# A change to a kernel

A Trainium2 kernel in raw Bass. Each change is traced through the code before it is run; then its result is given, and at the end why.

## The inputs

From the reference program:

~~~python
kernel_name = 'mk_gnn_resnorm_d2_gnn_r8_f34a00'
~~~

The reference program's inputs, by name, type and shape:

~~~text
x: float32 [3125, 1024]
src: int32 [50000]
dst: int32 [50000]
L0_gnn_W: float32 [1024, 1024]
L0_gnn_att_src: float32 [4, 256]
L0_gnn_att_dst: float32 [4, 256]
L0_gnn_bias: float32 [1024]
L1_gnn_rms_w: float32 [1024]
L1_gnn_W_down: float32 [1024, 256]
L1_gnn_Wl: float32 [256, 256]
L1_gnn_Wr: float32 [256, 256]
L1_gnn_att: float32 [4, 64]
L1_gnn_W_up: float32 [256, 1024]
~~~

## The kernel

This version passes the check below. Parts that the changes do not touch are left out, as marked.

~~~python
import concourse.bass as bass
from concourse import mybir
from contextlib import ExitStack
F32 = mybir.dt.float32
I32 = mybir.dt.int32
BF16 = mybir.dt.bfloat16
ALU = mybir.AluOpType
ACT = mybir.ActivationFunctionType
AX = mybir.AxisListType
P = 128
N, E, D, H, C = 3125, 50000, 1024, 4, 256
HID = 256
# ... lines 13 to 15 left out
NT = -(-N // P)
# ... lines 17 to 20 left out
NC = -(-E // P)
# ... lines 22 to 24 left out
U = 4
LOWT = BF16
WN = 64
NW = -(-N // WN)
NWP = 2 * NT
T = -(-(NC + NW - 1) // (2 * U)) * 2 * U
MISS = 4096.0
TB = T // NB
NG = T // U
NGC = -(-NC // U)
RINGC = 64
GU = 5
NU = NG // GU
# ... lines 38 to 46 left out
PARTS = 3
W9 = 2 * H + 1
# ... lines 49 to 51 left out
def wait(eng, sem, value):
    if not isinstance(value, int) or value > 0:
        eng.wait_ge(sem, value)
class Chain:
    def __init__(self, eng, sem, per=0, base=0):
        self.eng, self.sem, self.per, self.base, self.k = eng, sem, per, base, 0
# ... lines 58 to 64 left out
def pipelined(eng, n, stages, ahead=4, ring=2, unroll=1, stops=()):
    last = n + max(lag for lag, _ in stages)
    first = ahead + -ahead % ring
    body = ring * unroll
    count = max(0, (n - first) // body)
    def turns(v0, v1):
        for v in range(v0, min(v1, last)):
            for lag, f in stages:
                t = v - lag
                if 0 <= t < n:
                    f(t, t % ring, t // ring)
    turns(0, first)
    at, end = first, first + count * body
    for stop, act in [*stops, (end, None)]:
        assert at <= stop <= end and (stop - first) % body == 0
        if stop > at:
            with eng.Fori(0, (stop - at) // body) as i:
                for par in range(body):
                    for lag, f in stages:
                        c = at + par - lag
                        f(body * i + c, c % ring, unroll * i + c // ring)
        at = stop
        if act:
            act()
    turns(end, last)
def bc(ap, shape):
    return ap.to_broadcast(shape)
class StepTiles:
    def __init__(self, eng, dtab, name, steps=U, tiles=NT):
        self.eng, self.dtab, self.steps, self.tiles = eng, dtab, steps, tiles
        self.regs = [eng.alloc_register(f"{name}_d{j}") for j in range(steps)]
    def load(self, g):
        self.eng.reg_load(self.regs, self.dtab[0:1, bass.ds(g * self.steps, self.steps)])
        return [self.eng.snap(r, min_val=0, max_val=self.tiles - 1) for r in self.regs]
# ... lines 99 to 102 left out
    def wait(self, sem, value):
        if isinstance(value, int) and value <= 0:
            return
        self.pool.wait_ge(sem, value)
        self.pool.reg_alu(self.bound, self.bound, self.rows - 1, ALU.min)
    def rows_of(self, out, table, idx):
        return self.pool.indirect_dma_start(out, None, table, bass.IndirectOffsetOnAxis(ap=idx, axis=0),
                                            bounds_check=self.bound, oob_is_err=False)
# ... lines 111 to 115 left out
def order_edges(nc, sem, psum, dst, src, dst_t, src_t, bound, load_weights, arena,
                constants):
    assert KEY_BLOCKS * KEYS == E and ROW * 125 == E
    with ExitStack() as ph:
        def sb(name, shape, dt=F32):
            return ph.enter_context(nc.sbuf_tensor("order_" + name, shape, dt))
# ... lines 122 to 241 left out
def gnn_kernel(nc, x, src, dst, w0, att_s, att_d, bias, rms_w, w_down, wl, wr, att1, w_up, out):
# ... lines 243 to 247 left out
    xp_t = nc.dram_tensor("xp_table", ((NT - 1) * P + WN, D), F32, kind="Internal").ap()
    x1_t = nc.dram_tensor("x1_table", (NP, D), F32, kind="Internal").ap()
    xe_t = nc.dram_tensor("edge_rows", (NG, P, U * XLW), F32, kind="Internal").ap()
    xl_t = nc.dram_tensor("xl_table", (NP, XLW), F32, kind="Internal").ap()
    top = ExitStack()
    def sem(name):
        return top.enter_context(nc.semaphore(name))
# ... lines 255 to 258 left out
    with top:
        def keep(name, shape, dt=F32):
            return top.enter_context(nc.sbuf_tensor(name, shape, dt))
        ident = keep("ident", [P, P])
        iotar = keep("iotar", [P, P])
        pidx = keep("pidx", [P, 1])
        ldst = keep("ldst", [P, T])
        wdst = keep("wdst", [P, T])
        isrc = keep("isrc", [P, T], I32)
        csrc = keep("csrc", [P, T], I32)
        isfirst = keep("isfirst", [P, T])
        tabs = keep("tabs", [P, T], I32)
        dtab, wtab, ctab, tick = tabs[0:1, :], tabs[32:33, :], tabs[64:65, :], tabs[96:97, :]
        rs_f = keep("rs_f", [TB, NB, P], LOWT)
        rs_b = keep("rs_b", [TB, NB, P], LOWT)
        pen = keep("pen", [TB, NB, P], LOWT)
        lead = [keep(f"lead_{d}", [TB, NB, P], LOWT) for d in "fb"]
        any_f = keep("any_f", [H, T])
        any_b = keep("any_b", [H, T])
        w9 = keep("w9", [P, T, W9])
        acc = keep("acc", [P, NT, D])
# ... lines 280 to 289 stand in the diff
        s_xp = sem("p1_xp")
        FIRST_K = 4
        with ExitStack() as ph:
            def sb(name, shape, dt=F32):
                return ph.enter_context(nc.sbuf_tensor(name, shape, dt))
            w9f = w9[:].rearrange("p t n -> p (t n)")
            atts, attd = w9f[:, 0:D], w9f[:, D:2 * D]
            NJ = 4
            junk = w9f[:, 2 * D:2 * D + NJ * C].rearrange("p (j n) -> p j n", j=NJ)
            NPAIR = -(-NT // 2)
            GROUPS, COLS = 4, 32
            QUADS = [range(q, min(q + GROUPS, NPAIR)) for q in range(0, NPAIR, GROUPS)]
            aT = w9f[:, 0:len(QUADS) * 2 * P].rearrange("p (q n) -> p q n", q=len(QUADS))
            W_FIRST = 3
            HALF = 4 * GROUPS
            assert 5 * KEYS + EC <= (NT - 1) * D
# ... lines 306 to 319 left out
            lasti, lastf, lastw = isrc[0:1, 0:NC], wdst[0:1, 0:NC], isfirst[0:1, 0:NC]
            iotc = any_f[0:1, 0:NC]
            ones = any_b[0:1, 0:P]
            iotf = zacc[0:1].rearrange("p t n -> p (t n)")[:, 0:T]
            ioti, ioty, less = tabs[:, 0:NC], csrc[0:1, :], ldst[0:TB, 0:NC]
            wa = nt0[:].rearrange("p t i n -> p (t i n)")[:, 0:2 * KD * COLS].bitcast(F32)\
# ... lines 326 to 329 left out
            assert NPAIR * 2 * P >= 2 * D + NJ * C
# ... lines 331 to 380 left out
            def load_x(sp, pairs):
                for p in pairs:
                    if p == NPAIR - 1:
                        sp.dma_start(acc[0:N_LAST, 2 * p, :], x[p * 2 * P:N, :]).then_inc(s_xi[p], 16)
# ... lines 385 to 388 left out
            def constants(pool):
# ... lines 390 to 392 left out
                nc.gpsimd.memset(acc[:, NT - 1, :], 0.0).then_inc(s_pad, 1)
                nc.gpsimd.memset(ident[:], 0.0).then_inc(s_ident, 1)
# ... lines 395 to 397 left out
                nc.gpsimd.iota(ioti, pattern=[[WN, NC]], base=0, channel_multiplier=0).then_inc(s_iota, 1)
                pool.wait_ge(s_iota, 1)
                nc.gpsimd.tensor_copy(iotc, ioti[0:1, :]).then_inc(s_iota, 1)
                nc.gpsimd.iota(stepi[:], pattern=[[WN * TB, NB]], base=0, channel_multiplier=WN).then_inc(s_iota, 1)
# ... lines 402 to 405 left out
                nc.gpsimd.tensor_copy(iotar[:], ioti[:, 0:P]).then_inc(s_iota, 1)
# ... lines 407 to 413 left out
            order_edges(nc, sem, psum, dst, src, dst_t, src_t, bound, load_weights, acc[:].rearrange("p t n -> p (t n)"),
# ... lines 415 to 440 left out
            with nc.Block() as block:
# ... lines 442 to 486 left out
                def _(act):
                    def evict(t):
                        act.wait_ge(s_tr, t + 1)
                        r = t % 2
                        nc.scalar.activation(acc[:, t, :], psum[:, 2 * r:2 * r + 2].rearrange("p b n -> p (b n)"),
                                             ACT.Copy).then_inc(s_xT, 1)
                    def take_a(q):
                        act.wait_ge(s_am, q + 1)
                        n = min(2 * P, (NT - 2 * GROUPS * q) * P)
                        nc.scalar.activation(aT[:, q, 0:n], psum[:, 4 + 2 * (q % 2), 0:n], ACT.Copy).then_inc(s_ac, 1)
# ... lines 497 to 507 left out
                    nc.scalar.activation(ldst[:], psum[:, 4, 0:T], ACT.Copy).then_inc(s_tq, 1)
                    nc.scalar.activation(wdst[:], psum[:, 7, 0:T], ACT.Copy).then_inc(s_tq, 1)
# ... lines 510 to 513 left out
                def _(pe):
# ... lines 515 to 526 left out
                    def products_a(q):
                        if q == 0:
                            pe.wait_ge(s_wa, 1)
                        tiles = min(2 * QUADS[q][-1] + 2, NT)
                        pe.wait_ge(s_xT, tiles)
# ... lines 532 to 545 left out
                    def sums(i):
# ... lines 547 to 576 left out
                def _(dve):
# ... lines 578 to 620 left out
                    link(nc.vector.scalar_tensor_tensor(out=dneg[:], in0=ci[:], scalar=float(WN), in1=step128[:],
                                                        op0=ALU.mult, op1=ALU.subtract))
                    link(nc.vector.tensor_scalar(di[:], dneg[:], -1.0 / WN, None, ALU.mult))
                    link(nc.vector.tensor_scalar_min(dcl[:], di[:], float(NW - 1)))
# ... lines 625 to 632 left out
                    link(nc.vector.scalar_tensor_tensor(out=toff[:], in0=toff[:], scalar=float(WN), in1=dneg[:],
                                                        op0=ALU.mult, op1=ALU.add))
                    dve.wait_ge(s_cs, 1)
                    nc.vector.tensor_copy(chi[:].rearrange("p q j -> p (q j)"), psum[:, 5, 0:NGC * U])
# ... lines 637 to 645 left out
                    link(nc.vector.scalar_tensor_tensor(out=val, in0=wrow, scalar=float(WN), in1=val,
# ... lines 647 to 660 left out
                    nc.vector.tensor_copy(af[:], bc(lead_f[:, :, P - 1:P], [TB, NB, H]))
                    nc.vector.tensor_copy(ab[:], bc(val[:, :, 0:1], [TB, NB, H])).then_inc(s_lw, 1)
# ... lines 663 to 670 left out
                    link(nc.vector.tensor_copy(nt0[:, :, 0, :], nodes))
                    link(nc.vector.tensor_copy(as0[:, :, 0, :], a_sum))
                    for i in range(1, PARTS):
                        link(nc.vector.tensor_tensor(nodes, nodes, nt0[:, :, i - 1, :], ALU.subtract))
                        link(nc.vector.tensor_tensor(a_sum, a_sum, as0[:, :, i - 1, :], ALU.subtract))
                        link(nc.vector.tensor_copy(nt0[:, :, i, :], nodes))
                        link(nc.vector.tensor_copy(as0[:, :, i, :], a_sum))
                    dve.wait_ge(s_tp, 1)
                    nc.vector.tensor_copy(isrc[:], psum[:, 5, 0:T]).then_inc(s_tq, 1)
                    nc.vector.tensor_copy(isfirst[:], psum[:, 6, 0:T]).then_inc(s_tq, 1)
                    dve.wait_ge(s_tp, 2)
                    nc.vector.tensor_copy(wtab, psum[0:1, 7, 0:T])
                    nc.vector.scalar_tensor_tensor(out=ctab, in0=psum[0:1, 7, 0:T], scalar=-1.0, in1=iotf,
                                                   op0=ALU.mult, op1=ALU.add)
                    nc.vector.tensor_copy(dtab, psum[0:1, 6, 0:T])
        scan = ScanSems(sem)
        s_clr = sem("rows_cleared")
        s_zero = sem("sums_cleared")
        s_r = [[sem(f"p2_r{i}_{j}") for j in range(U)] for i in range(3)]
        s_last_xp = sem("p1_last_xp")
        assert N_LAST <= WN and NT % 2
        rows = w_sb[:].rearrange("p (g j) n -> p g j n", g=2)
        with ExitStack() as ph:
            def sb(name, shape, dt=F32):
                return ph.enter_context(nc.sbuf_tensor(name, shape, dt))
            xp_st = sb("xp_st", [P, 2, D])
            bias_bc = sb("bias_bc", [P, D])
            lt = sb("lt_bc", [P, GU, U, P], BF16)
            onehot_t = sb("onehot_t", [P, 2, U, P], BF16)
            at_dst = sb("at_dst", [P, GU, U, 2 * H])
            esum = sb("esum", [P, 2, U, H])
            low_bc = sb("low_bc", [P, GU, U, P], BF16)
            onehot_low = sb("onehot_low", [P, 2, U, P], BF16)
            onehot_hi = sb("onehot_hi", [P, 2, U, NT])
# ... lines 705 to 708 left out
            v, sv, fw, bw = (acc[0:TB, KEPT + 2 * i:KEPT + 2 * i + 2, :].rearrange("p t (b h e) -> p (t b) h e", b=2, h=H)
                             for i in range(4))
            assert NB == 4 and KEPT + 8 < NU and GU * NU == NG
            s_bias = sem("p1_bias")
            s_xe = sem("p1_xe")
            s_xs = [sem(f"p1_xs{i}") for i in range(2)]
# ... lines 715 to 730 left out
            def pairs(eng, unit):
# ... lines 732 to 736 left out
                for u in range(2 * (PICK_UNITS // 2), NU):
                    unit(u, u % 2, u)
            with nc.Block() as block:
                @block.sync
                def _(sp):
                    sp.dma_start(bias_bc[:], bias.partition_broadcast(P)).then_inc(s_bias, 16)
                    def store_xp(u, s, m):
                        sp.wait_ge(s_xe, u + 1)
                        sp.dma_start(xp_t[bass.ds(u * P, P), :], xp_st[:, s, :]).then_inc(s_xs[s], 16)
                    pipelined(sp, NT - 1, [(0, store_xp)], 2, 2)
                    sp.wait_ge(s_xe, NT)
                    for i in range(2):
                        sp.dma_start(xp_t[(NT - 1) * P:(NT - 1) * P + WN, i * 512:(i + 1) * 512],
                                     xp_st[WN * i:WN * (i + 1), 0, 0:512]).then_inc(s_last_xp, 16)
                @block.scalar
                def _(act):
# ... lines 753 to 771 left out
                    act.wait_ge(s_xp, NU)
# ... lines 773 to 782 left out
                    def take_weights(b):
                        act.wait_ge(scan["t4"], b + 1)
                        nc.scalar.activation(w9[:, b * TB:(b + 1) * TB, 0:H].rearrange("p t h -> p h t"),
                                             psum[:, 4 + 2 * (b % 2), 0:H * TB].rearrange("p (h t) -> p h t", h=H),
                                             ACT.Copy).then_inc(s_wv, 1)
# ... lines 788 to 797 left out
                def _(pe):
                    tiles = StepTiles(pe, dtab, "p1")
# ... lines 800 to 848 left out
                    pe.wait_ge(s_lg, NG)
# ... lines 850 to 895 left out
                def _(dve):
# ... lines 897 to 901 left out
                    def onehots(g, i, s, m):
                        dve.wait_ge(s_lt[i], loaded(i, m))
                        wait(dve, s_pg, g - 1)
                        nc.vector.tensor_scalar(onehot_t[:, s].rearrange("p j e -> p (j e)"),
                                                lt[:, i].rearrange("p j e -> p (j e)"), pidx[:], None,
                                                ALU.is_equal).then_inc(s_ot, 1)
# ... lines 908 to 911 left out
                    def logits(g, i, s):
                        cs = chunks.load(g)
                        dve.wait_ge(s_at, g + 1)
                        dve.wait_ge(s_hd, min(g + 1, NGC) if isinstance(g, int) else g + 1)
# ... lines 916 to 923 left out
                    def compare_sources(q, i, s, m):
                        dve.wait_ge(s_lt[i], loaded(i, m))
                        wait(dve, s_hp, q - 1)
                        nc.vector.tensor_scalar(onehot_low[:, s].rearrange("p j e -> p (j e)"),
                                                low_bc[:, i].rearrange("p j e -> p (j e)"), pidx[:], None,
                                                ALU.is_equal).then_inc(s_hl, 1)
                        nc.vector.tensor_tensor(
                            onehot_hi[:, s], bc(iotar[:, 0:NT].unsqueeze(1), [P, U, NT]),
                            bc(chi[:, bass.ds(q, 1), :].rearrange("p a j -> p (a j)").unsqueeze(2), [P, U, NT]),
                            ALU.is_equal).then_inc(s_hh, 1)
                    def pick_sources(q, s):
# ... lines 935 to 937 left out
                        nc.vector.tensor_tensor(
                            picked[:], psum[:, 6 + s, 0:U * NT * H].rearrange("p (j t h) -> p j t h", j=U, t=NT),
                            bc(onehot_hi[:, s].unsqueeze(3), [P, U, NT, H]), ALU.mult).then_inc(s_hm, 1)
# ... lines 941 to 944 left out
                    def evict_xp(u, r, m):
# ... lines 946 to 948 left out
                        wait(dve, s_xs[r], 16 * m)
# ... lines 950 to 986 left out
                    for b in range(NB):
                        dve.wait_ge(scan["t1"], b + 1)
                        nc.vector.tensor_tensor(v[:, b], psum[0:TB, 4 + b, :].rearrange("p (h e) -> p h e", h=H),
                                                bc(pen[:, b, :].unsqueeze(1), [TB, H, P]), ALU.add).then_inc(s_vd, 1)
# ... lines 991 to 1023 left out
                    def first_weights(b):
                        dve.wait_ge(scan["t4"], b + 1)
                        nc.vector.tensor_tensor(w9[:, b * TB:(b + 1) * TB, H:2 * H].rearrange("p t h -> p h t"),
                                                psum[:, 5 + 2 * (b % 2), 0:H * TB].rearrange("p (h t) -> p h t", h=H),
                                                bc(isfirst[:, b * TB:(b + 1) * TB].unsqueeze(1), [P, H, TB]), ALU.mult)\
# ... lines 1029 to 1037 left out
                            shift(b - 2, back[b - 2])
                    evict_xp(23, 1, 11)
                    first_weights(0)
                    dve.wait_ge(scan["m"], NB)
                    for b in range(1, NB):
                        first_weights(b)
                        if b < NB - 1:
                            nc.vector.memset(acc[:, KEPT + 2 + 2 * b:KEPT + 4 + 2 * b, :], 0.0)
                    dve.wait_ge(s_xp, NT)
                    dve.wait_ge(s_xs[0], 16 * 12)
                    for i in range(2):
                        half = slice(WN * i, WN * (i + 1))
                        last = nc.vector.tensor_tensor(xp_st[half, 0, 0:512], psum[half, 0, :],
# ... lines 1051 to 1068 stand in the diff
                    nc.gpsimd.memset(acc[:, NU:NT, :], 0.0).then_inc(s_zero, 1)
                    gather = PoolGather(pool, N, bound)
                    for i in range(2):
                        gather.wait(s_xs[i], 16 * ((NT - 1) // 2))
                    gather.wait(s_last_xp, 32)
                    for i in range(T):
                        g, j = i // U, i % U
                        if i == 2 * U:
                            gather.wait(s_clr, 1)
                        gather.wait(s_mm, i - 3 * U + 1)
# ... lines 1079 to 1143 stand in the diff
        SUMS = NWP * 2 * HS
        SUMS0 = 4 * NB * H * P
        acc1, acc1_odd = (accf[:, SUMS0 + i * SUMS:SUMS0 + (i + 1) * SUMS].rearrange("p (w h n) -> p w h n", w=NWP, h=2) for i in range(2))
        with ExitStack() as ph:
            def sb(name, shape, dt=F32):
                return ph.enter_context(nc.sbuf_tensor(name, shape, dt))
            zn = sb("zn", [P, NT, W9])
            wd = sb("wd", [P, KD, HID])
            rmsw = sb("rmsw", [P, KD])
            wlr = sb("wlr", [P, KH, 2 * XLW])
            att_bc = sb("att_bc", [P, HID])
            noself = sb("noself", [P, NT])
            wself = sb("wself", [P, NT, H])
# ... lines 1157 to 1161 left out
            g0 = w9[:].rearrange("p t n -> p (t n)")[:, 0:3 * D].rearrange("p (s n) -> p s n", s=3)
# ... lines 1163 to 1177 left out
            both = sb("both", [P, H])
            att_lin = w9[:].rearrange("p t n -> p (t n)")[:, 3 * D:3 * D + HID]
# ... lines 1180 to 1188 left out
            def slots(s, m):
                return s % 2, 3 * m + s // 2, s % 3, 2 * m + s // 3
            with nc.Block() as block:
                @block.gpsimd
                def _(pool):
# ... lines 1194 to 1197 left out
                    def store_x1(t, s, m):
                        s2, m2, s3, m3 = slots(s, m)
                        order.wait(S["x1"], t + 1)
                        pool.dma_start(x1_t[bass.ds(t * P, P), :], y[:, s3, :]).then_inc(s_x1s[s3], 16)
                    def store_xl(t, s, m):
                        s2, m2, s3, m3 = slots(s, m)
                        order.wait(S["sf"], t + 1)
                        pool.dma_start(xl_t[bass.ds(t * P, P), :], xls[:, s2, 0:XLW]).then_inc(s_xls[s2], 16)
                    pipelined(pool, NT, [(3, store_x1), (6, store_xl)], AHEAD, 6)
                @block.sync
                def _(sp):
                    def load_sums(t, s, m):
                        s2, m2, s3, m3 = slots(s, m)
# ... lines 1211 to 1216 left out
                    def load(t, s, m):
                        s2, m2, s3, m3 = slots(s, m)
                        wait(sp, S["mv"], t - 2)
                        if isinstance(t, int) and t == 0:
                            sp.wait_ge(S["clr"], 1)
                        rows, xp_rows = (N_LAST, WN) if isinstance(t, int) and t == NT - 1 else (P, P)
                        sp.dma_start(xpt[0:xp_rows, s3, :], xp_t[bass.ds(t * P, xp_rows), :]).then_inc(s_ld[s3], 16)
                        for r0, r1 in LAST_PARTS if rows == N_LAST else ((0, P),):
                            sp.dma_start(xin[r0:r1, s3, :], x[bass.ds(t * P + r0, r1 - r0), :]).then_inc(s_ld[s3], 16)
# ... lines 1226 to 1242 left out
                def _(act):
                    act.wait_ge(S["z"], 1)
                    act.wait_ge(S["clr"], 3)
                    def divide(t, s, m):
                        s2, m2, s3, m3 = slots(s, m)
                        act.wait_ge(s_g[s3], 64 * m3 + 64)
# ... lines 1249 to 1253 left out
                    def deviation(t, s, m):
                        s2, m2, s3, m3 = slots(s, m)
                        act.wait_ge(S["mv"], t + 1)
                        nc.scalar.activation(sd[:, s2:s2 + 1], mv[:, s2, 1:2], ACT.Sqrt, bias=eps[:, 0:1])                          .then_inc(S["sd"], 1)
                    def normalise(t, s, m):
                        s2, m2, s3, m3 = slots(s, m)
# ... lines 1260 to 1264 left out
                    def take_xT(t, s, m):
                        s2, m2, s3, m3 = slots(s, m)
                        act.wait_ge(S["tr"], t + 1)
                        wait(act, S["hp"], t - 1)
                        nc.scalar.activation(xT[:, s2].rearrange("p k n -> p (k n)"),
                                             psum[:, 2 * s2:2 * s2 + 2].rearrange("p a b -> p (a b)"),
                                             ACT.Copy).then_inc(S["xT"], 1)
                    def take_hT(t, s, m):
                        s2, m2, s3, m3 = slots(s, m)
                        act.wait_ge(S["ht"], t + 1)
                        wait(act, S["lr"], t - 1)
                        nc.scalar.activation(hT[:, s2].rearrange("p k n -> p (k n)"), psum[:, 5, 0:HID],
                                             ACT.Copy).then_inc(S["hT"], 1)
                    def take_xlr(t, s, m):
                        s2, m2, s3, m3 = slots(s, m)
# ... lines 1280 to 1282 left out
                        nc.scalar.activation(xls[:, s2, :], psum[:, 6, 0:XLW], ACT.Copy).then_inc(S["xlr"], 1)
                        nc.scalar.activation(xr[:, bass.ds(t, 1), 0:XLW].rearrange("p a n -> p (a n)"),
                                             psum[:, 7, 0:XLW], ACT.Copy).then_inc(S["xlr"], 1)
# ... lines 1286 to 1288 left out
                def _(pe):
# ... lines 1290 to 1295 left out
                    def transposes(t, s, m):
                        s2, m2, s3, m3 = slots(s, m)
# ... lines 1298 to 1303 left out
                    def down(t, s, m):
                        s2, m2, s3, m3 = slots(s, m)
# ... lines 1306 to 1311 left out
                    def transposes_h(t, s, m):
                        s2, m2, s3, m3 = slots(s, m)
# ... lines 1314 to 1318 left out
                    def left_right(t, s, m):
                        s2, m2, s3, m3 = slots(s, m)
# ... lines 1321 to 1332 left out
                def _(dve):
                    sums = Chain(dve, sem("n_zc"))
                    dve.wait_ge(S["zt"], 1)
                    sums(nc.vector.tensor_copy(zn[:].rearrange("p t n -> p (t n)"), psum[:, 0, 0:NT * W9]))
                    divisor(nc, sums, zn[:], noself, wself, rz, sw, 0.0).then_inc(S["z"], 1)
# ... lines 1338 to 1359 left out
                    def combine(t, s, m):
                        s2, m2, s3, m3 = slots(s, m)
                        linkB.tile(t)
                        wait(dve, S["tr"], t - 2)
                        wait(dve, s_x1s[s3], 16 * m3)
                        dve.wait_ge(S["y0"], t + 1)
                        dve.wait_ge(s_ld[s3], 32 * m3 + (48 if isinstance(t, int) and t == NT - 1 else 32))
# ... lines 1367 to 1380 left out
                    def factors(t, s, m):
                        s2, m2, s3, m3 = slots(s, m)
# ... lines 1383 to 1388 left out
                    def rms(t, s, m):
                        s2, m2, s3, m3 = slots(s, m)
                        dve.wait_ge(S["sr"], t + 1)
                        nc.vector.reciprocal(rr[:, s2:s2 + 1], sr[:, s2:s2 + 1]).then_inc(S["rr"], 1)
                    def scale_h(t, s, m):
                        s2, m2, s3, m3 = slots(s, m)
# ... lines 1395 to 1399 left out
                    def self_logit(t, s, m):
                        s2, m2, s3, m3 = slots(s, m)
# ... lines 1402 to 1420 left out
        with ExitStack() as ph:
            def sb(name, shape, dt=F32):
                return ph.enter_context(nc.sbuf_tensor(name, shape, dt))
# ... lines 1424 to 1435 left out
            s_r = [sem(f"q_r{i}") for i in range(2)]
# ... lines 1437 to 1446 left out
            with nc.Block() as block:
                @block.gpsimd
                def _(pool):
                    gather = PoolGather(pool, N, bound)
                    for g in range(NGC + 2):
                        if g >= 2:
                            gather.wait(s_r[g % 2], 64 * (g // 2))
                            gather.wait(s_fetched, g - 2)
                            nc.gpsimd.memset(tick[:, g - 2:g - 1], 0).then_inc(s_fetched, 1)
                        if g < NGC:
# ... lines 1457 to 1460 left out
                            for c in range(g * U, (g + 1) * U):
                                gather.rows_of(rows[:, c % RINGC, :], xl_t, csrc[:, c:c + 1]).then_inc(s_r[g % 2], 16)
                @block.sync
                def _(sp):
# ... lines 1465 to 1468 left out
                    def store_rows(g, s, m):
# ... lines 1470 to 1475 left out
                        sp.wait_ge(s_fetched, sp.snap(group_of, min_val=0, max_val=NGC - 1) + 1)
# ... lines 1477 to 1481 left out
                    for i in range(4):
                        sp.wait_ge(s_xe[i], 64 * (-(-(NG - i) // 4)))
                @block.scalar
                def _(act):
                    act.dma_start(att_bc[:], att1.rearrange("h c -> (h c)").partition_broadcast(P)).then_inc(s_att, 16)
                    def load(g, s, m):
                        wait(act, s_ot, g - (LTR - 1))
                        act.dma_start(lt[:, s].rearrange("p j e -> p (j e)"),
                                      local_t[bass.ds(g * U, U), :].rearrange("j e -> (j e)").partition_broadcast(P))\
                           .then_inc(s_lt[s], 16)
# ... lines 1492 to 1494 left out
                    def self_logits(g, s, m):
                        s2 = s % 2
                        act.wait_ge(s_pg, g + 1)
                        nc.scalar.activation(w9[:, bass.ds(g * U, U), 0:2 * H], psum[:, 4 * s2:4 * s2 + 4, HID:XRW],
                                             ACT.Copy).then_inc(s_sc, 1)
                    for g in range(LTR):
                        load(g, g, 0)
                    for p, k in casts:
# ... lines 1503 to 1505 left out
                        nc.scalar.activation(xr_parts[:, t0:t1, k, :], xr[:, t0:t1, :], ACT.Copy).then_inc(s_cast, 1)
                    def take_self(b):
                        act.wait_ge(scan["t1"], scan.base["t1"] + b + 1)
                        nc.scalar.activation(sv[:, b].rearrange("p (k h) e -> p k (h e)", k=2), psum[0:TB, 2:4, 0:2 * P], ACT.Copy).then_inc(scan["sv"], 1)
# ... lines 1510 to 1512 left out
                def _(pe):
                    tiles = StepTiles(pe, dtab, "q1")
# ... lines 1515 to 1518 left out
                    def group(g, s2, m):
                        ds = tiles.load(g)
                        cs = chunks.load(g)
                        for j in range(U):
                            pe.reg_alu(slot[j], chunks.regs[j], RINGC - 1, ALU.bitwise_and)
                        ss = [pe.snap(r, min_val=0, max_val=RINGC - 1) for r in slot]
                        pe.reg_alu(last_group, chunks.regs[U - 1], 2, ALU.logical_shift_right)
                        pe.reg_alu(group_of, last_group, 0, ALU.max)
                        done = pe.snap(group_of, min_val=0, max_val=NGC - 1) + 1
                        pe.wait_ge(s_ot, g + 1)
                        if isinstance(g, int):
                            for p, (t0, t1) in enumerate(PIECES):
                                if t0 * 2 // U == g:
                                    pe.wait_ge(s_cast, ready[p])
                        wait(pe, s_pd, g - 1)
                        for j in range(U):
                            for k in range(PARTS):
                                nc.tensor.matmul(psum[:, 4 * s2 + j, 0:XRW], onehot_t[:, s2, j, :],
                                                 xr_parts[:, bass.ds(ds[j], 1), k, :].rearrange("p a n -> p (a n)"),
                                                 start=(k == 0), stop=False)
                        pe.wait_ge(s_fetched, done)
                        for j in range(U):
                            last = nc.tensor.matmul(psum[:, 4 * s2 + j, 0:XLW], ident[:],
                                                    rows[:, bass.ds(ss[j], 1), :].rearrange("p a n -> p (a n)"),
                                                    start=False, stop=True)
                        last.then_inc(s_pg, 1)
# ... lines 1545 to 1558 left out
                def _(dve):
                    def onehots(g, s, m):
                        dve.wait_ge(s_lt[s], 16 * m + 16)
                        wait(dve, s_pg, g - 1)
                        nc.vector.tensor_scalar(onehot_t[:, s % 2].rearrange("p j e -> p (j e)"),
                                                lt[:, s].rearrange("p j e -> p (j e)"), pidx[:], None,
                                                ALU.is_equal).then_inc(s_ot, 1)
# ... lines 1566 to 1618 left out
        with ExitStack() as ph:
            def sb(name, shape, dt=F32):
                return ph.enter_context(nc.sbuf_tensor(name, shape, dt))
# ... lines 1622 to 1624 left out
            s_r = [sem(f"r_r{i}") for i in range(3)]
            def load_rows(sp, g, s):
                sp.dma_start(rows[:, s].rearrange("p (a j) n -> p a (j n)", a=2),
                             xe_t.rearrange("(g a) p n -> g a p n", a=2)[bass.ds(g, 1)]
                             .rearrange("g a p n -> p (g a) n")).then_inc(s_r[s], 16)
            FIRST = 3
            def first_loads(sp):
# ... lines 1632 to 1634 left out
                for a in range(2):
                    sp.dma_start(xl_in[WN * a:WN * (a + 1)],
                                 xl_t[:, a * P:(a + 1) * P].rearrange("(w n) c -> n w c", n=WN)).then_inc(s_last[1], 16)
# ... lines 1638 to 1643 left out
            onehot = accf[:, 0:2 * U4 * WN].rearrange("p (s j n) -> p s j n", s=2, j=U4)
            assert 2 * U4 * WN <= SUMS0
            msg = sb("msg8", [P, 2, U2, H, HS])
            s_o, s_mp, s_ma, s_mm, s_acc = (sem("r_" + n) for n in "o mp ma mm acc".split())
# ... lines 1648 to 1651 left out
            with nc.Block() as block:
                @block.sync
                def _(sp):
                    def load(g, s, m):
                        if isinstance(g, int) and g < FIRST:
                            return
                        wait(sp, s_ma, (g - 2) * U2)
                        wait(sp, s_mp, g - 2)
                        load_rows(sp, g, s)
                    pipelined(sp, NG2, [(0, load)], 3, 3)
                @block.gpsimd
                def _(pool):
                    waits = PoolGather(pool, N, bound)
                    def weigh(g, s, m):
                        r, m3, s = s % 3, 2 * m + s // 3, s % 2
# ... lines 1667 to 1675 left out
                def _(act):
                    def weights(g, s, m):
                        r, m3, s = s % 3, 2 * m + s // 3, s % 2
                        wait(act, s_mm, (g - 1) * U2)
                        nc.scalar.activation(msg[:, s, :, :, HD:HS],
                                             w9[:, bass.ds(g * U2, U2), 0:2 * H].rearrange("p j (k h) -> p j h k", k=2),
                                             ACT.Copy)
                        act.wait_ge(s_r[r], 16 * m3 + 16)
                        for j in range(U2):
                            for h in range(POOL_HEADS, H):
                                last = nc.scalar.activation(
                                    msg[:, s, j, h, 0:HD], rows[:, r, j, h * HD:(h + 1) * HD], ACT.Copy,
                                    scale=w9[:, bass.ds(g * U2 + j, 1), h:h + 1].rearrange("p a b -> p (a b)"))
                            last.then_inc(s_ma, 1)
                    pipelined(act, NG2, [(0, weights)], 6, 6)
                @block.tensor
                def _(pe):
                    def group(g, s, m):
                        u, first, s = s // 2, (s % 2) * U2, s % 2
                        pe.wait_ge(s_o, 2 * m + u + 2)
                        pe.wait_ge(s_mp, g + 1)
                        for j in range(U2):
                            pe.wait_ge(s_ma, g * U2 + j + 1)
                            if j == U2 - 1:
                                wait(pe, s_acc, g * U2 + SHARED + 1)
                            elif j == SHARED:
                                wait(pe, s_acc, g * U2)
                            else:
                                wait(pe, s_acc, g * U2 + j - 7)
                            bank, c = sums_of(j)
                            for a in range(2):
                                last = nc.tensor.matmul(psum[WN * a:WN * (a + 1), bank, c:c + 2 * HS], onehot[:, u, first + j, :],
                                                        msg[:, s, j, 2 * a:2 * a + 2, :].rearrange("p h n -> p (h n)"),
                                                        start=True, stop=True)
                            last.then_inc(s_mm, 1)
                    pipelined(pe, NG2, [(0, group)], 4, 4)
                @block.vector
                def _(dve):
                    tiles = StepTiles(dve, wtab, "r1", U4, NW)
                    nc.vector.tensor_copy(nodes_row, iotar[:, 0:WN]).then_inc(s_o, 1)
                    dve.wait_ge(s_o, 1)
                    def build(u, s, m, steps=U4):
                        wait(dve, s_mm, (u - 1) * U4)
                        nc.vector.tensor_tensor(
                            onehot[:, s, 0:steps], bc(nodes_row.unsqueeze(1), [P, steps, WN]),
                            bc(wdst[:, bass.ds(u * U4, steps)].unsqueeze(2), [P, steps, WN]), ALU.is_equal).then_inc(s_o, 1)
                    def add(u, s, m):
                        windows = tiles.load(u)
                        for j in range(U4):
                            add_step(u * U4 + j, j, windows[j])
                    def add_step(i, j, window):
                        dve.wait_ge(s_mm, i + 1)
                        wait(dve, s_acc, i - 1)
                        sums = acc1_odd if j % 2 else acc1
                        av = sums[:, bass.ds(window, 1)].rearrange("p a h n -> p (a h n)")
                        bank, c = sums_of(j % U2)
# ... lines 1732 to 1740 left out
        with ExitStack() as ph:
            def sb(name, shape, dt=F32):
                return ph.enter_context(nc.sbuf_tensor(name, shape, dt))
# ... lines 1744 to 1756 left out
            F = {n: sem("f_" + n) for n in "z eps zc own_w own_e own g tr gT up s mv sd D rs o".split()}
            s_out = [sem(f"f_out{i}") for i in range(2)]
            AHEAD = 8
            with nc.Block() as block:
# ... lines 1761 to 1846 left out
                def _(dve):
                    sums = Chain(dve, F["zc"])
# ... lines 1849 to 1895 left out
def weigh_edges(nc, scan, tag, psum, w9, ident, isfirst, rs_f, rs_b, lead, pen, any_f, any_b, sums,
                first_rows, buffers, early, s_vd):
    with ExitStack() as ph:
        def sb(name, shape, dt=F32):
            return ph.enter_context(nc.sbuf_tensor(f"{tag}_{name}", shape, dt))
# ... lines 1901 to 2028 left out
~~~

## The check

Each version is built for the chip and then run in the instruction-level simulator with its race detector on. The run must end, and the outputs must be finite and agree with the reference within bounds. A version can fail by a data race, a semaphore race, a deadlock, NaN or inf, wrong values, a read of memory that it has not written, or a refusal by the build. The simulator fills memory that was never written with NaN and refuses most reads of bytes that still belong to an earlier tile.

## Change 1, to the kernel above

~~~diff
--- before.py
+++ after.py
@@ -280,10 +280,11 @@
         zacc = keep("zacc", [P, NWP, W9])
         front = top.enter_context(ExitStack())
         w_sb = front.enter_context(nc.sbuf_tensor("w0_sb", [P, KD, D], F32))
-        ga = front.enter_context(nc.sbuf_tensor("ga", [P, NGC * U, H], F32))
-        nt0 = front.enter_context(nc.sbuf_tensor("nt0", [P, NT, PARTS, 2 * H], BF16))
-        as0 = front.enter_context(nc.sbuf_tensor("as0", [P, NT, PARTS, H], BF16))
-        chi = front.enter_context(nc.sbuf_tensor("chi", [P, NGC, U], F32))
+        lookups = top.enter_context(ExitStack())
+        ga = lookups.enter_context(nc.sbuf_tensor("ga", [P, NGC * U, H], F32))
+        nt0 = lookups.enter_context(nc.sbuf_tensor("nt0", [P, NT, PARTS, 2 * H], BF16))
+        as0 = lookups.enter_context(nc.sbuf_tensor("as0", [P, NT, PARTS, H], BF16))
+        chi = lookups.enter_context(nc.sbuf_tensor("chi", [P, NGC, U], F32))
         xT_all = acc[:].rearrange("p t (k n) -> p t k n", k=KD)
         bound = nc.gpsimd.alloc_register("row_bound")
         psum = top.enter_context(nc.psum_tensor("banks", [P, 8, 512], F32))
@@ -1051,18 +1052,25 @@
                                                        bias_bc[half, i * 512:(i + 1) * 512], ALU.add)
                     last.then_inc(s_xe, 1)
                     scan.end(link.k)
+        lookups.close()
         with ExitStack() as ph:
             def sb(name, shape, dt=F32):
                 return ph.enter_context(nc.sbuf_tensor(name, shape, dt))
+            BUFS = 3
+            BANKS = 6
+            assert 3 * U % BANKS == 0
             rows_c = sb("rows0_c", [P, 1, U, D])
             slots = [rows[:, 0], rows[:, 1], rows_c[:, 0]]
-            onehot = sb("onehot0", [P, 2, U, WN])
-            wone = sb("wone", [P, 2, U, H, WN])
+            onehot = sb("onehot0", [P, BUFS, U, WN])
+            wone = sb("wone", [P, BUFS, U, H, WN])
             accw = acc[:].rearrange("p t (w n) -> p (t w) n", w=2)
             s_o = sem("p2_o")
             s_pa = sem("p2_pa")
             s_mm = sem("p2_mm")
             s_acc = sem("p2_acc")
+            def banks(r, j):
+                b = (r * U + j) % BANKS
+                return b, psum[0:WN, BANKS + b % 2, (b // 2) * 16:(b // 2) * 16 + W9]
             with nc.Block() as block:
                 @block.gpsimd
                 def _(pool):
@@ -1079,65 +1087,64 @@
                         gather.rows_of(slots[g % 3][:, j, :], xp_t, isrc[:, i:i + 1]).then_inc(s_r[g % 3][j], 16)
                 @block.scalar
                 def _(act):
-                    def weights(g, s, m):
-                        s = s % 2
-                        act.wait_ge(s_o, g + 1)
+                    def weights(g, r, m):
+                        act.wait_ge(s_o, 2 * g + 2)
                         for j in range(U):
-                            wait(act, s_mm, (g - 2) * U + j + 1)
-                            for h in range(H):
-                                last = nc.scalar.activation(wone[:, s, j, h, :], onehot[:, s, j, :], ACT.Copy,
+                            for h in range(1, H):
+                                last = nc.scalar.activation(wone[:, r, j, h, :], onehot[:, r, j, :], ACT.Copy,
                                                             scale=w9[:, bass.ds(g * U + j, 1), h:h + 1].rearrange("p a b -> p (a b)"))
                             last.then_inc(s_pa, 1)
-                    pipelined(act, NG, [(0, weights)], 6, 6)
+                    pipelined(act, NG, [(0, weights)], 3, 3)
                 @block.tensor
                 def _(pe):
-                    def group(g, s, m):
-                        r, m3, s = s % 3, 2 * m + s // 3, s % 2
+                    def group(g, r, m):
                         for j in range(U):
                             i = g * U + j
-                            pe.wait_ge(s_r[r][j], 16 * m3 + 16)
+                            bank, sums = banks(r, j)
+                            pe.wait_ge(s_r[r][j], 16 * m + 16)
                             pe.wait_ge(s_pa, i + 1)
-                            wait(pe, s_acc, i - 3)
+                            wait(pe, s_acc, i - BANKS + 1)
                             for k in range(2):
                                 for a in range(2):
                                     h = 2 * a + k
-                                    nc.tensor.matmul(psum[WN * a:WN * (a + 1), j, k * C:(k + 1) * C],
-                                                     wone[:, s, j, h, :], slots[r][:, j, h * C:(h + 1) * C],
+                                    nc.tensor.matmul(psum[WN * a:WN * (a + 1), bank, k * C:(k + 1) * C],
+                                                     wone[:, r, j, h, :], slots[r][:, j, h * C:(h + 1) * C],
                                                      start=True, stop=True)
-                            nc.tensor.matmul(psum[0:WN, 4 + j, 0:W9], onehot[:, s, j, :],
+                            nc.tensor.matmul(sums, onehot[:, r, j, :],
                                              w9[:, bass.ds(i, 1), :].rearrange("p a n -> p (a n)"),
                                              start=True, stop=True).then_inc(s_mm, 1)
-                    pipelined(pe, NG, [(0, group)], 6, 6)
+                    pipelined(pe, NG, [(0, group)], 3, 3)
                 @block.vector
                 def _(dve):
                     tiles = StepTiles(dve, wtab, "p2", U, NW)
-                    def group(g, s, m, build=True, add=True):
-                        if add:
-                            ds = tiles.load(g - 1)
+                    def build(g, r, m):
+                        wait(dve, s_mm, (g - BUFS + 1) * U)
+                        nc.vector.tensor_tensor(
+                            onehot[:, r], bc(iotar[:, 0:WN].unsqueeze(1), [P, U, WN]),
+                            bc(wdst[:, bass.ds(g * U, U)].unsqueeze(2), [P, U, WN]), ALU.is_equal).then_inc(s_o, 1)
+                        dve.wait_ge(s_o, 2 * g + 1)
+                        nc.vector.tensor_tensor(
+                            wone[:, r, :, 0, :], onehot[:, r],
+                            bc(w9[:, bass.ds(g * U, U), 0:1], [P, U, WN]), ALU.mult).then_inc(s_o, 1)
                         if isinstance(g, int) and g == 1:
+                            nc.vector.memset(rows_c[:], 0.0).then_inc(s_clr, 1)
+                    def add(g, r, m):
+                        ds = tiles.load(g)
+                        if isinstance(g, int) and g == 0:
                             dve.wait_ge(s_zero, 1)
                         for j in range(U):
-                            if add:
-                                i = (g - 1) * U + j
-                                dve.wait_ge(s_mm, i + 1)
-                                wait(dve, s_acc, i)
-                                av = accw[:, bass.ds(ds[j], 1), :].rearrange("p a n -> p (a n)")
-                                zv = zacc[0:WN, bass.ds(ds[j], 1), :].rearrange("p a n -> p (a n)")
-                                nc.vector.tensor_tensor(zv, psum[0:WN, 4 + j, 0:W9], zv, ALU.add)
-                                nc.vector.tensor_tensor(av, psum[:, j, :], av, ALU.add).then_inc(s_acc, 1)
-                            if build and j == 0:
-                                wait(dve, s_mm, (g - 1) * U)
-                                wait(dve, s_pa, (g - 1) * U)
-                                nc.vector.tensor_tensor(
-                                    onehot[:, s], bc(iotar[:, 0:WN].unsqueeze(1), [P, U, WN]),
-                                    bc(wdst[:, bass.ds(g * U, U)].unsqueeze(2), [P, U, WN]), ALU.is_equal).then_inc(s_o, 1)
-                                if isinstance(g, int) and g == 0:
-                                    for i in range(2):
-                                        dve.wait_ge(s_xs[i], 16 * ((NT - 1) // 2))
-                                    dve.wait_ge(s_last_xp, 32)
-                                    nc.vector.memset(rows_c[:], 0.0).then_inc(s_clr, 1)
-                    pipelined(dve, NG, [(0, lambda g, s, m: group(g, s, m, True, not (isinstance(g, int) and g == 0)))], unroll=2)
-                    group(NG, 0, NG // 2, False, True)
+                            i = g * U + j
+                            bank, sums = banks(r, j)
+                            dve.wait_ge(s_mm, i + 1)
+                            wait(dve, s_acc, i)
+                            av = accw[:, bass.ds(ds[j], 1), :].rearrange("p a n -> p (a n)")
+                            zv = zacc[0:WN, bass.ds(ds[j], 1), :].rearrange("p a n -> p (a n)")
+                            nc.vector.tensor_tensor(zv, sums, zv, ALU.add)
+                            nc.vector.tensor_tensor(av, psum[:, bank, :], av, ALU.add).then_inc(s_acc, 1)
+                    for i in range(2):
+                        dve.wait_ge(s_xs[i], 16 * ((NT - 1) // 2))
+                    dve.wait_ge(s_last_xp, 32)
+                    pipelined(dve, NG, [(0, build), (2, add)], 3, 3)
         front.close()
         accf = acc[:].rearrange("p t n -> p (t n)")
         xr = accf[:, 0:NT * XRW].rearrange("p (t n) -> p t n", n=XRW)
~~~

### Trace

1. The diff in order.
   - `ga`, `nt0`, `as0`, `chi` move from stack `front` to a new stack `lookups`, closed before the aggregation phase.
   - `onehot0` and `wone` grow from 2 to 3 slots. `BANKS = 6` and `banks(r, j)` map a step to a product bank and to a column range of PSUM bank 6 or 7.
   - ACT writes only heads 1 to 3 of `wone`, waits on `s_o` at 2g+2, and loses its `s_mm` wait.
   - PE takes r and m from ring 3, waits `s_acc` at i-BANKS+1, and writes `sums`.
   - DVE splits into `build` (lag 0) and `add` (lag 2). It writes head 0 of `wone`, moves the `rows_c` memset to g == 1, and waits on the stores first.

2. Sizes. NT = 25, NC = 391, NW = 49, so T = ceil(439/8)*8 = 440 and NG = 110. For `pipelined(…, 3, 3)`: first = 3, body = 3, count = 107//3 = 35, end = 108. Turns 0 to 2 are unrolled, the loop covers 3 to 107, and the tail covers 108 and 109 (up to 111 on DVE). In the loop `add` has c = 1, 2, 3, so r = 1, 2, 0 and g = 3i+1, 3i+2, 3i+3. Ring slots agree with g % 3, and every turn is produced once.

3. Does the early close of `lookups` free something still read? Stack order is `w_sb` and then the four tiles, and the close follows the Block of the previous phase. `rows` views `w_sb`, which stays in `front`. The printed aggregation code reads none of the four. Freed bytes: ga 392*4*4 = 6272, nt0 1200, as0 600, chi 1568, total 9640. Added: onehot 1024 and wone 4096, total 5120. The phase shrinks by 4520 bytes per partition.

4. Slot reuse of `onehot` and `wone`. `wait(dve, s_mm, (g - BUFS + 1) * U)` gives 4 at g = 3, which is all four steps of group 0, the last user of slot 0. At g = 50 it asks for 192, the end of group 47. At g = 109 it asks for 428, the end of group 106. PE reached those counts only after `s_pa`, so ACT's reads of the old `onehot` are also finished. ACT's removed `s_mm` wait is covered through `act.wait_ge(s_o, 2 * g + 2)`, since the DVE increment follows that same `s_mm` wait.

5. Is head 0 written before PE reads it? DVE increments `s_o` to 2g+1, waits for that count, and writes `wone[:, r, :, 0, :]` with an increment to 2g+2. The wait covers the same-engine read after write that the Trainium skill's VectorE page says needs a semaphore. ACT waits 2g+2, then increments `s_pa`; PE waits `s_pa` at i+1. All four heads are ordered. Shapes: output [P, 4, 64], `onehot` [P, 4, 64], and w9 [P, 4, 1] broadcast to [P, 4, 64]. They match.

6. Gather counts. Group g uses `slots[g % 3]` and `s_r[g % 3][j]`. PE waits 16*m+16 with m = g//3: 16 at g = 0, 32 at g = 3, and 592 at g = 109 (m = 36). The gather waits `s_mm` at i-11 before refilling, so step i-12 has been read. `rows_c` is cleared by build 1 and `gather.wait(s_clr, 1)` sits at i == 8, before its first fill. DVE's waits on `s_xs` and `s_last_xp` concern stores of the previous phase, so they do not block on this one.

7. Could the pipeline stall? build(3) wants `s_mm` 4, which needs no adds, because PE steps 0 to 5 have non-positive `s_acc` waits. build(5) wants 12 and follows add(2), which brings `s_acc` to 12. PE step 11 wants only 6. At the tail, build(109) wants 428 after add(106) gives `s_acc` 428, and PE step 427 wants 422. There is no cycle.

8. Product banks. r*U+j equals i mod 12, so the bank is i mod 6. Step 6 reuses bank 0 and waits `s_acc` 1, the add of step 0. Step 437 reuses the bank of 431 and waits 432. The product bank is read by DVE only before that increment, so it is ordered.

9. Sums banks. `psum[0:WN, BANKS + b % 2, (b // 2) * 16:…+ W9]` gives step 0 bank 6 columns 0:9, step 1 bank 7 columns 0:9, step 2 bank 6 columns 16:25, step 3 bank 7 columns 16:25, step 4 bank 6 columns 32:41, step 5 bank 7 columns 32:41. The columns are disjoint for six steps, so bytes do not collide, and `start=True, stop=True` leaves no open partial sum for another matmul to disturb.

10. Is disjointness enough between PE and DVE? The Trainium skill's PSUM page says two engines on one bank and 32-partition quadrant at once raise a collision, even at disjoint columns, and that the guard must be by bank and quadrant. Both engines use partitions 0:64, quadrants 0 and 1. PE at step 2 waits `s_r[0][2]` 16, `s_pa` 3, and `wait(pe, s_acc, -3)`, which emits nothing. It then writes bank 6. DVE in add(0) waits `s_mm` 1 and executes `nc.vector.tensor_tensor(zv, sums, zv, ALU.add)`, reading bank 6 columns 0:9. Nothing makes step 2's matmul wait for that read, and the read waits only for step 0.

11. Could another wait order this pair incidentally? `s_pa` 3 comes from ACT group 0, which depends on build(0), not on an add. Gathers 0 to 7 depend on no add or later matmul. DVE may be late after build(2), but no wait makes it follow step 2's matmul. In the middle, step i = 200 requires `s_acc` 195, so reads of steps 196 and 198, both in bank 6, may be outstanding while PE writes bank 6. Step 438 requires 433, leaving 434 and 436 open. The exposure recurs at almost every step.

12. Comparison with the replaced lines: `psum[0:WN, 4 + j, 0:W9]` gave each of four steps its own sums bank, and `wait(pe, s_acc, i - 3)` retired step i-4, the previous owner. The later phase also has special waits on `s_acc` for `j == SHARED` and `j == U2 - 1`, consistent with guarding a shared bank. The new wait is sized for six product banks, while the sums banks repeat every two steps.

13. Remaining accesses: `add` waits `s_acc` i before updating `zacc` and `acc`, so consecutive steps on one window are serial. `s_zero` is awaited in add(0). Each add has one PSUM input and one SBUF input, which is legal.

14. Weighing: space, slots, gather counts and progress close. The sharing of banks 6 and 7 between PE writes and DVE reads with only a six-step guard remains unordered from step 2 on. The forecast is a PSUM bank conflict reported as a race, ahead of any value comparison. The remaining doubt is whether the check treats disjoint columns of one bank as conflicting.

Verdict before the run: it fails with a data race (chance of passing: 12 in 100).

### Result

The version failed with a data race.

~~~text
PsumBankConflict: PSUM bank conflict (core 0): PE WRITE(banks) and the earlier DVE READ(banks) both use PSUM bank 6, partitions 0-31, and nothing orders them: the earlier instruction is DVE instruction #1622 and engine PE is only synchronized with DVE instructions through #1616.
Prior Instruction I-12939 : DVE TensorTensor out=[dt.float32@zacc_set:R[DVE_tmp_12944][[450, 64], [1, 9]]] in=[dt.float32@banks_set+3072:[[4096, 64], [1, 9]], dt.float32@zacc_set:R[DVE_tmp_12944][[450, 64], [1, 9]]] op=AluOpType.add 
Current Instruction I-12536 :  PE Matmult out=[dt.float32@banks_set+3088:[[4096, 64], [1, 9]]] in=[dt.float32@w9_set+18:[[3960, 128], [1, 9]], dt.float32@onehot0_set+128:[[768, 128], [1, 64]]] start_tensor_calc=True stop_tensor_calc=True tile_size=(128, 64) tile_position=(0, 0)  update:S[p2_mm]++1
~~~

## Trying a fix

Step 10 found this: PE's write at `banks`+3088 is step 2's sums, DVE's read at 3072 is step 0's, both in bank 6, with PE ordered only through #1616, before #1622. The repair must order whole sums banks, in both directions, while keeping six product banks.

~~~diff
--- before.py
+++ after.py
@@ -1071,5 +1071,5 @@
             def banks(r, j):
                 b = (r * U + j) % BANKS
-                return b, psum[0:WN, BANKS + b % 2, (b // 2) * 16:(b // 2) * 16 + W9]
+                return b, psum[0:WN, BANKS + b // 3, (b % 3) * 16:(b % 3) * 16 + W9]
             with nc.Block() as block:
                 @block.gpsimd
@@ -1104,5 +1104,5 @@
                             pe.wait_ge(s_r[r][j], 16 * m + 16)
                             pe.wait_ge(s_pa, i + 1)
-                            wait(pe, s_acc, i - BANKS + 1)
+                            wait(pe, s_acc, i - bank % 3 - 3)
                             for k in range(2):
                                 for a in range(2):
@@ -1136,5 +1136,6 @@
                             i = g * U + j
                             bank, sums = banks(r, j)
-                            dve.wait_ge(s_mm, i + 1)
+                            written = i - bank % 3 + 3
+                            dve.wait_ge(s_mm, min(written, T) if isinstance(g, int) else written)
                             wait(dve, s_acc, i)
                             av = accw[:, bass.ds(ds[j], 1), :].rearrange("p a n -> p (a n)")
~~~

Three consecutive steps now fill one sums bank. PE enters triple t after `s_acc` 3t-3, so triple t-2 is read; DVE reads only after `s_mm` 3t+3. Product reuse stays covered, since 3t-3 is at least i-5. The risk is a stall: `add(0)` may want `s_mm` 6, but `build(2)` precedes it, and the tail's 441 is capped at T = 440. A fault hidden behind the first remains possible. Chance of passing: 86 in 100.

The patched version passed the check.

The run confirms the cause: with only bank ownership and its two waits changed, the conflict is gone. It is a cure on the simulator; the patched version was not run on a chip. It gives up some overlap: an add may wait for up to two later steps, and a triple's first two steps need `s_acc` i-3 and i-4 instead of i-5. The three hunks were tested together.

## Why change 1 failed

The deciding rule is in the message and on the Trainium skill's PSUM page: two engines on one bank and quadrant must be ordered even at disjoint columns. The page measured `PSUM_COLLISION` and wrong data on trn2, so accesses that overlap in time could return wrong data on a chip; this kernel was not run on a chip. Before the change, each j had its own sums bank and `wait(pe, s_acc, i - 3)` retired its previous reader.

The trace in hindsight. The forecast was right. Steps 9 to 11 decided it, and they hold: the mapping of steps to two sums banks, the bank and quadrant rule, and the missing wait for step 2. The result settles step 14's doubt: disjoint columns of one bank do count as a conflict. Step 12 rested partly on the later phase, where the mapping `sums_of` is left out, but the verdict did not need it. The patched version passed, so the check found no further fault in the patched code.

To carry over. When a change packs several steps' PSUM results into fewer banks, list for each bank and quadrant the accesses of different engines, and check that waits order each pair, in either direction; disjoint columns in a shared quadrant do not protect.
